# A change to a kernel

A Trainium2 kernel in Tile for eight cores. Each change is traced through the code before it is run; then its result is given, and at the end why.

## The inputs

From the reference program:

~~~python
kernel_name = 'mk_vit_tower_cls_d1_tok_img512_r4_8c1fb7'
~~~

The reference program's inputs, by name, type and shape, before any split over the cores:

~~~text
x: bfloat16 [32, 1, 128, 128]
cls_tok: bfloat16 [1, 1, 128]
L0_tok_W1_w: bfloat16 [128, 256]
L0_tok_W1_b: bfloat16 [128]
L0_tok_W1_sw: bfloat16 [128, 256]
L0_tok_W1_sb: bfloat16 [128]
L0_tok_W2_w: bfloat16 [128, 256]
L0_tok_W2_b: bfloat16 [128]
L0_tok_W2_sw: bfloat16 [128, 256]
L0_tok_W2_sb: bfloat16 [128]
L0_tok_W3_w: bfloat16 [128, 128]
L0_tok_W3_b: bfloat16 [128]
L0_tok_eps_in1: bfloat16 [256]
L0_tok_eps_out1: bfloat16 [128]
L0_tok_eps_in2: bfloat16 [256]
L0_tok_eps_out2: bfloat16 [128]
L0_attn_Wq: bfloat16 [128, 128]
L0_attn_bq: bfloat16 [128]
L0_attn_Wk: bfloat16 [128, 128]
L0_attn_bk: bfloat16 [128]
L0_attn_Wv: bfloat16 [128, 128]
L0_attn_bv: bfloat16 [128]
L0_attn_Wo: bfloat16 [128, 128]
L0_attn_bo: bfloat16 [128]
L0_attn_rel_k: bfloat16 [137, 16]
L0_attn_rel_v: bfloat16 [137, 16]
L0_ffn_Wr: bfloat16 [8, 128]
L0_ffn_br: bfloat16 [8]
L0_ffn_W1: bfloat16 [8, 128, 256]
L0_ffn_b1: bfloat16 [8, 256]
L0_ffn_W2: bfloat16 [8, 256, 128]
L0_ffn_b2: bfloat16 [8, 128]
~~~

## The kernel

This version passes the check below.

~~~python
import math
import ml_dtypes
import numpy as np
from concourse import bass, mybir
from concourse.libnrt import (
    PhysicalAddress,
    get_dma_mask_from_physical,
    logical_to_physical_core_id,
)
BF = mybir.dt.bfloat16
F32 = mybir.dt.float32
AF = mybir.ActivationFunctionType
OP = mybir.AluOpType
AX = mybir.AxisListType
B = 4
T = 65
N = B * T
H = 8
GS = (16, 16, 16, 12, 5)
G0 = (0, 16, 32, 48, 60)
QG = 16
NG = 5
SCALE = 1.0 / math.sqrt(128.0)
SAFE = 60.0
def input_shard_spec():
    return {"x": (("core_a", "core_b", "hbm"), None, None, None)}
def _np_consts():
    ident = np.eye(128)
    cen = np.eye(128) - 1.0 / 128
    mean = np.full((128, 128), 1.0 / 128)
    oneq = np.zeros((128, 4, 128))
    for j in range(4):
        oneq[:, j, 32 * j : 32 * j + 32] = 1
    hm = np.zeros((128, H, QG))
    for h in range(H):
        hm[h * 16 : h * 16 + 16, h] = 1.0
    par = np.zeros((128, 2))
    for p in range(128):
        par[p, (p // 16) % 2] = 1.0
    pos = np.arange(64, dtype=np.float32)[:, None]
    div = np.exp(np.arange(0, 128, 2, dtype=np.float32) * (-math.log(10000.0) / 128))
    ang = pos * div
    pe = np.stack([np.sin(ang), np.cos(ang)], axis=-1).reshape(64, 128)
    pet = np.concatenate([np.zeros((128, 1)), pe.T], axis=1)
    petl = pet - pet.astype(ml_dtypes.bfloat16).astype(np.float64)
    parts = [("ident", ident), ("cen", cen), ("mean", mean), ("pet", pet), ("petl", petl), ("par", par),
             ("oneq", oneq.reshape(128, 512)), ("hm", hm.reshape(128, H * QG))]
    cols, o = {}, 0
    for n, p in parts:
        cols[n] = (o, o + p.shape[1])
        o += p.shape[1]
    c = np.concatenate([p for _, p in parts], axis=1)
    return np.ascontiguousarray(c.astype(ml_dtypes.bfloat16)), cols
def _bc(ap, dim, n):
    a = [list(d) for d in ap.ap]
    a.insert(dim, [0, n])
    return bass.AP(ap.tensor, ap.offset, a)
def _dram(t, offset, dims):
    ap = t[:] if not isinstance(t, bass.AP) else t
    return bass.AP(ap.tensor, ap.offset + offset, [list(d) for d in dims])
def kernel(tc, ins, outs):
    nc = tc.nc
    I = {k.replace("L0_", ""): v for k, v in ins.items()}
    cst_np, ccol = _np_consts()
    cst_d = nc.inline_tensor(cst_np, name="cst_d")
    nck = cst_np.shape[1]
    out = outs[0]
    def flat(name):
        a = I[name]
        return a[tuple(slice(None) for _ in a.shape)]
    with (
        tc.sbuf_pool(name="sb", bufs=1) as sb,
        tc.sbuf_pool(name="rot", bufs=3) as rot,
        tc.psum_pool(name="psa", bufs=1) as psa,
        tc.psum_pool(name="ps", bufs=6) as psp,
        nc.allow_non_contiguous_dma(reason="small vectors as columns"),
    ):
        def psum(shape, name, dt=F32):
            return psp.tile(shape, dt, tag="ps", name=name)
        def t(shape, name, dt=BF):
            return sb.tile(shape, dt, name=name)
        every = t([T, 8, 512], "every")
        cst = t([128, nck], "cst")
        epc = t([128, 6], "epc")
        bsc = t([128, 4], "bsc")
        w1, w2, s1, s2 = (t([128, 256], n) for n in ("w1", "w2", "s1", "s2"))
        w3 = t([128, 128], "w3")
        xr = t([32, 2048], "xr")
        tokc = t([128, 2], "tokc")
        qkc = t([128, 4], "qkc")
        b1c = t([128, 8, 2], "b1c")
        wq, wk, wv, wo = (t([128, 128], n) for n in ("wq", "wk", "wv", "wo"))
        rk = t([65, 2, 16], "rk")
        rv = t([65, 65, 16], "rv")
        wrt = t([128, 8], "wrt")
        brr = t([T, 8], "brr")
        f1 = t([128, 8, 128, 2], "f1")
        f2 = t([128, 8, 2, 128], "f2")
        b2r = t([128, 128], "b2r")
        NP = 3 * T + 128
        hns = [t([128, NP], f"hn{i}") for i in range(2)]
        kT = t([128, NP], "kT")
        u = t([128, B, T], "u")
        comb = t([T, 160], "comb")
        rkt = t([128, 192], "rkt")
        eps5 = t([128, 1], "eps5", F32)
        tiny = t([128, 1], "tiny", F32)
        rvr = t([65, 65, H, 16], "rvr")
        def col(name, r=1):
            return _dram(flat(name), 0, [[1, 128], [128, r]])
        c0 = ccol["par"][1]
        sy, ac, gp = nc.sync, nc.scalar, nc.gpsimd
        PEE, ACE, DVE = mybir.EngineType.PE, mybir.EngineType.Activation, mybir.EngineType.DVE
        order = tc.manual_schedule(engines={PEE, ACE, DVE, mybir.EngineType.Pool})
        order.__enter__()
        wz = t([128, 512], "wz")
        nc.vector.memset(wz[:], 0.0)
        nc.vector.memset(b2r[:], 0.0)
        sy.dma_start(out=epc[:, 4:5], in_=col("tok_eps_out1"))
        ac.dma_start(out=epc[:, 5:6], in_=col("tok_eps_out2"))
        gp.dma_start(out=epc[:, 0:2], in_=col("tok_eps_in1", 2))
        ac.dma_start(out=epc[:, 2:4], in_=col("tok_eps_in2", 2))
        sy.dma_start(out=xr[:], in_=_dram(I["x"][:, :, :, :], 0, [[2048, 32], [1, 2048]]))
        sy.dma_start(out=cst[:, 0:c0], in_=cst_d[:, 0:c0])
        sy.dma_start(out=w1[:], in_=flat("tok_W1_w"))
        sy.dma_start(out=s1[:], in_=flat("tok_W1_sw"))
        sy.dma_start(out=w2[:], in_=flat("tok_W2_w"))
        sy.dma_start(out=s2[:], in_=flat("tok_W2_sw"))
        gp.dma_start(out=tokc[:, 0:1], in_=col("tok_W3_b"))
        gp.dma_start(out=tokc[:, 1:2], in_=_dram(I["cls_tok"][:, :, :], 0, [[1, 128], [1, 1]]))
        gp.dma_start(out=bsc[:, 0:1], in_=col("tok_W1_b"))
        gp.dma_start(out=bsc[:, 1:2], in_=col("tok_W1_sb"))
        gp.dma_start(out=bsc[:, 2:3], in_=col("tok_W2_b"))
        gp.dma_start(out=bsc[:, 3:4], in_=col("tok_W2_sb"))
        sy.dma_start(out=w3[:], in_=flat("tok_W3_w"))
        sy.dma_start(out=rk[:], in_=_dram(flat("attn_rel_k"), 64, [[16, 65], [65 * 16, 2], [1, 16]]))
        sy.dma_start(out=rv[:], in_=_dram(flat("attn_rel_v"), 64, [[16, 65], [16, 65], [1, 16]]))
        sy.dma_start(out=wq[:], in_=flat("attn_Wq"))
        sy.dma_start(out=wk[:], in_=flat("attn_Wk"))
        gp.dma_start(out=qkc[:, 0:1], in_=col("attn_bq"))
        sy.dma_start(out=cst[:, c0:nck], in_=cst_d[:, c0:nck])
        sy.dma_start(out=wv[:], in_=flat("attn_Wv"))
        sy.dma_start(out=wo[:], in_=flat("attn_Wo"))
        sy.dma_start(out=qkc[:, 2:3], in_=col("attn_bv"))
        sy.dma_start(out=qkc[:, 3:4], in_=col("attn_bo"))
        sy.dma_start(out=wrt[:], in_=_dram(flat("ffn_Wr"), 0, [[1, 128], [128, 8]]))
        sy.dma_start(out=brr[:], in_=_dram(flat("ffn_br"), 0, [[0, T], [1, 8]]))
        sy.dma_start(out=b1c[:], in_=_dram(flat("ffn_b1"), 0, [[2, 128], [256, 8], [1, 2]]))
        sy.dma_start(out=f1[:], in_=_dram(flat("ffn_W1"), 0, [[256, 128], [32768, 8], [1, 256]]))
        sy.dma_start(out=f2[:], in_=_dram(flat("ffn_W2"), 0, [[256, 128], [32768, 8], [1, 256]]))
        sy.dma_start(out=b2r[0:8, :], in_=flat("ffn_b2"))
        cc_ = lambda n: cst[:, ccol[n][0] : ccol[n][1]]
        ident, cen, mean, pet, petl = (cc_(n) for n in ("ident", "cen", "mean", "pet", "petl"))
        oneq = cc_("oneq").rearrange("p (j m) -> p j m", j=4)
        hm = cc_("hm").rearrange("p (h q) -> p h q", h=H)
        mm = nc.tensor.matmul
        ts = nc.vector.tensor_scalar
        tt = nc.vector.tensor_tensor
        stt = nc.vector.scalar_tensor_tensor
        act = nc.scalar.activation
        vcopy = nc.vector.tensor_copy
        def acc(o_, l_, r_, start=False, stop=False):
            mm(o_, l_, r_, start=start, stop=stop, skip_group_check=True)
        def warm(n, width=512):
            wp = psum([128, 512], nc.get_next_instruction_name().replace("-", "_"))
            for _ in range(n):
                mm(wp[:, 0:width], wz[:, 0:128], wz[:, 0:width], start=True, stop=True)
        warm(8)
        nc.scalar.preload_act_table_set("natural_log_exp_and_others")
        nc.vector.memset(eps5[:], 1e-5)
        nc.vector.memset(tiny[:], 1e-36)
        for z in (*hns, kT):
            nc.vector.memset(z[:, N:NP], 0.0)
        nc.vector.memset(rkt[:, 130:192], 0.0)
        sq = t([128, NP], "sq")
        ych = t([128, 2, NP], "ych")
        nc.vector.memset(sq[:, N:NP], 0.0)
        nc.vector.memset(ych[:, :, N:NP], 0.0)
        nc.vector.memset(u[:, :, 0:1], 0.0)
        nc.vector.memset(comb[:, 32:160], 0.0)
        ax = t([128, 6], "ax", F32)
        tt(out=ax[:], in0=epc[:], in1=epc[:], op=OP.mult)
        act(out=ax[:], in_=ax[:], func=AF.Ln, bias=tiny[:, 0:1])
        act(out=ax[:], in_=ax[:], func=AF.Exp, scale=-0.25)
        nc.scalar.preload_act_table(AF.Mish)
        xw = t([32, 8, 16, 16], "xw")
        fx = t([128, 6], "fx", F32)
        bn = t([128, 2], "bn", F32)
        diag = [t([128, 128], f"diag{i}") for i in range(2)]
        wn = [t([128, 2, 128], f"wn{i}") for i in range(2)]
        xT = t([128, 2, 256], "xT")
        vcopy(out=xw[:], in_=xr[:].rearrange("p (py wx px) -> p wx py px", wx=8, px=16))
        tt(out=fx[:], in0=ax[:], in1=epc[:], op=OP.mult)
        for i in range(2):
            ts(out=diag[i][:], in0=ident, scalar1=fx[:, 4 + i : 5 + i], scalar2=None, op0=OP.mult)
        xp = psum([128, 2, 8, 32], "xp", BF)
        for c in range(2):
            for wx in range(8):
                nc.tensor.transpose(
                    xp[:, c, wx, :], xw[:, wx, 8 * c : 8 * c + 8, :].rearrange("p a b -> p (a b)"),
                    ident[0:32, 0:32])
        tws = []
        for i, (w, s) in enumerate(((w1, s1), (w2, s2))):
            t1 = psum([128, 2, 128], f"t1_{i}")
            t2 = psum([128, 2, 128], f"t2_{i}")
            for c in range(2):
                mm(t1[:, c, :], w[:, c * 128 : c * 128 + 128], ident, start=c == 0, stop=c == 1)
            for c in range(2):
                mm(t2[:, c, :], s[:, c * 128 : c * 128 + 128], diag[i][:], start=c == 0, stop=c == 1)
            wt = t([128, 2, 128], f"wt{i}")
            nc.scalar.copy(out=wt[:], in_=t1[:])
            tws.append((wt, t2))
        vcopy(out=xT[:].rearrange("p c (bh wx) -> p c bh wx", wx=8), in_=xp[:].rearrange("p c wx bh -> p c bh wx"))
        w3t = t([128, 2, 128], "w3t")
        w3p = psum([128, 2, 128], "w3p")
        mm(w3p[:, 0, :], w3[:], cen, start=True, stop=False)
        mm(w3p[:, 1, :], w3[:], ident, start=False, stop=True)
        nc.scalar.copy(out=w3t[:], in_=w3p[:])
        def scaled(i):
            for c in range(2):
                stt(out=wn[i][:, c, :], in0=tws[i][1][:, c, :], scalar=fx[:, 2 * i + c : 2 * i + c + 1],
                    in1=tws[i][0][:, c, :], op0=OP.mult, op1=OP.add)
            stt(out=bn[:, i : i + 1], in0=bsc[:, 2 * i + 1 : 2 * i + 2], scalar=fx[:, 4 + i : 5 + i],
                in1=bsc[:, 2 * i : 2 * i + 1], op0=OP.mult, op1=OP.add)
        scaled(0)
        scaled(1)
        tokf = t([128, 2], "tokf", F32)
        gp.tensor_copy(out=tokf[:], in_=tokc[:])
        base = t([128, T], "base", F32)
        gp.tensor_scalar(out=base[:], in0=pet, scalar1=tokf[:, 0:1], scalar2=None, op0=OP.add)
        gp.tensor_tensor(out=base[:], in0=base[:], in1=petl, op=OP.add)
        gp.tensor_copy(out=base[:, 0:1], in_=tokf[:, 1:2])
        bases = [t([128, T], f"base{i}") for i in range(2)]
        gp.tensor_copy(out=bases[0][:], in_=base[:])
        gp.tensor_tensor(out=bases[1][:], in0=base[:], in1=bases[0][:], op=OP.subtract)
        rkr = t([65, 2, H, 16], "rkr")
        gp.tensor_copy(out=rkr[:], in_=_bc(rk[:], 2, H))
        for a0, a1 in ((49, 65),):
            gp.tensor_copy(out=rvr[:, a0:a1], in_=_bc(rv[:, a0:a1, :], 2, H))
        ycw = psa.tile([128, 512], F32, name="yc")
        yc = ycw[:, 0:N]
        yfw = psa.tile([128, 512], F32, name="yf")
        yf = yfw[:, 0:N]
        ycv = yc.rearrange("p (b t) -> p b t", b=B)
        yfv = yf.rearrange("p (b t) -> p b t", b=B)
        def idle(n, width=252):
            for _ in range(n):
                acc(yfw[:, N : N + width], wz[:, 0:128], wz[:, 0:width])
        gps = psum([128, 256], "gps")
        ips = psum([128, 256], "ips")
        for c in range(2):
            mm(gps[:], wn[0][:, c, :], xT[:, c, :], start=c == 0, stop=c == 1)
        for c in range(2):
            mm(ips[:], wn[1][:, c, :], xT[:, c, :], start=c == 0, stop=c == 1)
        for i in range(2):
            acc(ycv, cen, _bc(bases[i][:], 1, B), start=i == 0)
            acc(yfv, ident, _bc(bases[i][:], 1, B), start=i == 0)
        idle(2)
        gate = t([128, 256], "gate", F32)
        act(out=gate[:], in_=gps[:], func=AF.Mish, bias=bn[:, 0:1])
        nc.scalar.preload_act_table_set("natural_log_exp_and_others")
        stt(out=u[:, :, 1:T], in0=ips[:].rearrange("p (b l) -> p b l", b=B), scalar=bn[:, 1:2],
            in1=gate[:].rearrange("p (b l) -> p b l", b=B), op0=OP.add, op1=OP.mult)
        uf = u[:].rearrange("p b t -> p (b t)")
        acc(yc, w3t[:, 0, :], uf, stop=True)
        acc(yf, w3t[:, 1, :], uf)
        rkp = psum([128, 2, 65], "rkp")
        for i in range(2):
            mm(rkp[:, i, :], rkr[:, i].rearrange("p h d -> p (h d)"), ident[0:65, 0:65], start=i == 0, stop=i == 1)
        qkf = t([128, 4], "qkf", F32)
        parf = t([128, 2], "parf", F32)
        b1f = t([128, 16], "b1f", F32)
        wos = t([128, 1], "wos", F32)
        wop = t([128, 2, 2, 128], "wop")
        bof = t([128, 2], "bof", F32)
        bob = t([128, 1], "bob")
        ycb = t([128, N], "ycb")
        amax = t([128, 3], "amax", F32)
        qp = psum([128, N], "qp")
        kp = psum([128, N], "kp")
        sq0 = t([128, N], "sq0")
        lnv = t([128, N], "lnv", F32)
        rs0 = t([128, N], "rs0", F32)
        act(out=sq0[:], in_=yc, func=AF.Square)
        vp0 = psum([128, N], "var0")
        mm(vp0[:], mean, sq0[:], start=True, stop=True)
        vcopy(out=ycb[:], in_=yc)
        act(out=lnv[:], in_=vp0[:], func=AF.Ln, bias=eps5[:, 0:1])
        mm(qp[:], wq[:], ycb[:], start=True, stop=True)
        mm(kp[:], wk[:], ycb[:], start=True, stop=True)
        act(out=rs0[:], in_=lnv[:], func=AF.Exp, scale=-0.5)
        nc.scalar.copy(out=rkt[:, 0:130].rearrange("p (a b) -> p a b", a=2), in_=rkp[:])
        vcopy(out=qkf[:, 0:1], in_=qkc[:, 0:1])
        kpc = t([128, N], "kpc", F32)
        vcopy(out=kpc[:], in_=kp[:])
        idle(11)
        qn = t([128, N], "qn", F32)
        qb = t([128, B, T], "qb")
        qbf = qb[:].rearrange("p b t -> p (b t)")
        tt(out=qn[:], in0=qp[:], in1=rs0[:], op=OP.mult)
        ts(out=qbf, in0=qn[:], scalar1=qkf[:, 0:1], scalar2=None, op0=OP.add)
        gp.tensor_tensor(out=kT[:, 0:N], in0=kpc[:], in1=rs0[:], op=OP.mult)
        hn = hns[0]
        gp.tensor_tensor(out=hn[:, 0:N], in0=ycb[:], in1=rs0[:], op=OP.mult)
        for a0, a1 in ((33, 49), (17, 33), (5, 17), (0, 5)):
            gp.tensor_copy(out=rvr[:, a0:a1], in_=_bc(rv[:, a0:a1, :], 2, H))
        gp.memset(every[0:1, 0, 0:2], 0.0)
        qms, sps = [], []
        def mkq(g):
            n, q0 = GS[g], G0[g]
            qm = t([128, B, H, n], f"qm{g}")
            tt(out=qm[:], in0=_bc(qb[:, :, q0 : q0 + n], 2, H), in1=_bc(hm[:, :, 0:n], 1, B), op=OP.mult)
            qms.append(qm)
        mkq(0)
        mkq(1)
        nc.vector.tensor_reduce(out=amax[:, 2:3], in_=rkt[:, 0:130], axis=AX.X, op=OP.max, apply_absolute_value=True)
        for i, a in enumerate((qbf, kT[:, 0:N])):
            nc.vector.tensor_reduce(out=amax[:, i : i + 1], in_=a, axis=AX.X, op=OP.max, apply_absolute_value=True)
        bnd = t([128, 1], "bnd")
        stt(out=bnd[:], in0=amax[:, 1:2], scalar=amax[:, 2:3], in1=amax[:, 0:1], op0=OP.add, op1=OP.mult)
        for g in range(2, NG):
            mkq(g)
        v = t([T, B, 128], "v")
        for g in range(NG):
            t0, n = G0[g], GS[g]
            if g == 2:
                bp = psum([128, H], "bp")
                mm(bp[:], _bc(bnd[:], 1, 128)[:, :, 0], hm[:, :, 0], start=True, stop=True)
                top_b = t([1, 1], "top_b", F32)
                nc.vector.tensor_reduce(out=top_b[:], in_=bp[0:1], axis=AX.X, op=OP.max)
                flag = t([1, 1], "flag", mybir.dt.int32)
                ts(out=flag[:], in0=top_b[:], scalar1=SAFE / SCALE, scalar2=None, op0=OP.is_gt)
            qm = qms[g]
            if g == 2:
                vp = psum([128, B, 128], "vp")
                for b in range(B):
                    acc(vp[:, b, :], hn[:, b * T : b * T + 128], wv[:], start=b == 0, stop=b == B - 1)
            sp = psum([128, B, H, n], f"s{g}")
            for b in range(B):
                acc(sp[:, b], kT[:, b * T : b * T + 128], qm[:, b], start=b == 0)
            spv = sp[:].rearrange("p b h q -> p (b h) q")
            qmv = qm[:].rearrange("p b h q -> p (b h) q")
            for j in range(n):
                tk = t0 + j
                acc(spv[:, :, j], rkt[:, 64 - tk : 192 - tk], qmv[:, :, j], stop=j == n - 1)
            sps.append(sp)
        unsafe = nc.vector.value_load(flag[0:1, 0:1], min_val=0, max_val=1)
        F = B * H * QG
        with tc.If(unsafe == 1):
            sc = t([96, NG, F], "sc", F32)
            sx = t([96, NG * F], "sx", F32)
            mx = t([96, NG * F // 32], "mx", F32)
            mq = t([32, NG * F // 32], "mq", F32)
            nc.vector.memset(sc[:], -3e38)
            for g in range(NG):
                vcopy(out=sc[0:T, g, 0 : B * H * GS[g]], in_=sps[g][0:T].rearrange("p b h q -> p (b h q)"))
            nc.vector.transpose(out=sx[:], in_=sc[:].rearrange("p g f -> p (g f)"))
            nc.vector.reduce_max(out=mx[:], in_=sx[:].rearrange("p (k c) -> p k c", c=32), axis=AX.X)
            for q in (32, 64):
                vcopy(out=mq[:], in_=mx[q : q + 32])
                tt(out=mx[0:32], in0=mx[0:32], in1=mq[:], op=OP.max)
            vcopy(out=sx[0:32].rearrange("p (k c) -> p k c", c=32), in_=_bc(mx[0:32], 2, 32))
            mb = t([96, NG, F], "mb", F32)
            nc.vector.transpose(out=mb[0:32].rearrange("p g f -> p (g f)"), in_=sx[0:32])
            for q in (32, 64):
                vcopy(out=mb[q : q + 32], in_=mb[0:32])
            for g in range(NG):
                tt(out=sps[g][0:T].rearrange("p b h q -> p (b h q)"), in0=sc[0:T, g, 0 : B * H * GS[g]],
                   in1=mb[0:T, g, 0 : B * H * GS[g]], op=OP.subtract)
        vcopy(out=parf[:], in_=cc_("par"))
        vcopy(out=b1f[:], in_=b1c[:].rearrange("p e c -> p (e c)"))
        nc.vector.reduce_sum(out=wos[:], in_=wo[:], axis=AX.X)
        ts(out=wos[:], in0=wos[:], scalar1=-1.0 / 128, scalar2=None, op0=OP.mult)
        for p in range(2):
            ts(out=wop[:, 0, p, :], in0=wo[:], scalar1=wos[:, 0:1], scalar2=parf[:, p : p + 1],
               op0=OP.add, op1=OP.mult)
            ts(out=wop[:, 1, p, :], in0=wo[:], scalar1=parf[:, p : p + 1], scalar2=None, op0=OP.mult)
        vcopy(out=v[:], in_=vp[0:T])
        vcopy(out=qkf[:, 2:4], in_=qkc[:, 2:4])
        xs = t([128, 2, B, T], "xs")
        prs = [t([T, B, H, GS[g]], f"p{g}") for g in range(NG)]
        sus, rcs = [], []
        def expo(g):
            act(out=prs[g][:], in_=sps[g][0:T], func=AF.Exp, scale=SCALE)
        def sums(g):
            su = psum([128, B, 2, GS[g]], f"su{g}")
            prv = prs[g][:].rearrange("p b (j hh) q -> p j b hh q", hh=2)
            for j in range(4):
                acc(su[:], oneq[0:T, j], prv[:, j], start=j == 0, stop=j == 3)
            lr = rot.tile([128, B, 2, QG], F32, tag="lr", name=f"lr{g}")[:, :, :, 0 : GS[g]]
            act(out=lr, in_=su[:], func=AF.Ln)
            rc = rot.tile([128, B, 2, QG], F32, tag="rc", name=f"rc{g}")[:, :, :, 0 : GS[g]]
            act(out=rc, in_=lr, func=AF.Exp, scale=-1.0)
            rcs.append(rc)
        def project(g):
            q_ = slice(G0[g], G0[g] + GS[g])
            for k, y_ in ((0, ycv), (1, yfv)):
                for p in range(2):
                    acc(y_[:, :, q_], wop[:, k, p, :], xs[:, p, :, q_], stop=k == 0 and p == 1 and g == NG - 1)
        for g in range(3):
            expo(g)
        sums(0)
        for g in range(NG):
            t0, n, pr = G0[g], GS[g], prs[g]
            if g + 3 < NG:
                expo(g + 3)
            if g + 1 < NG:
                sums(g + 1)
            xx = psum([128, B, H, n], f"x{g}")
            for b in range(B):
                acc(xx[:, b], v[:, b, :], pr[:, b], start=b == 0)
            xxv = xx[:].rearrange("p b h q -> p (b h) q")
            prq = pr[:].rearrange("p b h q -> p (b h) q")
            for j in range(n):
                acc(xxv[:, :, j], rvr[:, 64 - t0 - j].rearrange("p h d -> p (h d)"), prq[:, :, j],
                    stop=j == n - 1)
            if g > 0:
                project(g - 1)
            rc = rcs[g]
            put = lambda q_: xs[q_, :, :, t0 : t0 + n].rearrange("p hh b q -> p b hh q")
            nd = 4
            if g in (1, 3):
                nd = 3
                xq = rot.tile([128, B, 2, QG], BF, tag="xq", name=f"xq{g}")
                q_ = slice(96, 128)
                nc.scalar.copy(out=xq[q_, :, :, 0:n], in_=xx[q_, :, 6:8, :])
                nc.gpsimd.tensor_tensor(out=put(q_), in0=xq[q_, :, :, 0:n], in1=rc[q_], op=OP.mult)
            for j in range(nd):
                q_ = slice(32 * j, 32 * j + 32)
                tt(out=put(q_), in0=xx[q_, :, 2 * j : 2 * j + 2, :], in1=rc[q_], op=OP.mult)
            if g == 1:
                bop = psum([128, 2], "bop")
                acc(bop[:, 0:1], wo[:], qkc[:, 2:3], start=True)
                tt(out=bof[:, 0:1], in0=bop[:, 0:1], in1=qkf[:, 3:4], op=OP.add)
                vcopy(out=bob[:], in_=bof[:, 0:1])
            if g == 2:
                acc(bop[:, 1:2], cen, bob[:], stop=True)
                vcopy(out=bof[:, 1:2], in_=bop[:, 1:2])
        idle(5)
        project(NG - 1)
        idle(4)
        act(out=sq[:, 0:N], in_=yc, func=AF.Square, bias=bof[:, 1:2])
        ts(out=ych[:, 0, 0:N], in0=yc, scalar1=bof[:, 1:2], scalar2=None, op0=OP.add)
        stt(out=ych[:, 1, 0:N], in0=yc, scalar=bof[:, 1:2], in1=ych[:, 0, 0:N], op0=OP.add, op1=OP.subtract)
        vp = psum([128, N], "var1")
        mm(vp[:], mean, sq[:, 0:N], start=True, stop=True)
        rp = psum([128, B, 9], "rp")
        for b in range(B):
            acc(rp[:, b, 8:9], sq[:, b * T : b * T + 128], mean[:, 0:1], start=b == 0)
        idle(5)
        act(out=lnv[:], in_=vp[:], func=AF.Ln, bias=eps5[:, 0:1])
        rst = t([T, B, 1], "rst", F32)
        act(out=rst[:], in_=rp[0:T, :, 8:9], func=AF.Ln, bias=eps5[0:T, 0:1])
        rs = t([128, N], "rs", F32)
        act(out=rs[:], in_=lnv[:], func=AF.Exp, scale=-0.5)
        act(out=rst[:], in_=rst[:], func=AF.Exp, scale=-0.5)
        nc.scalar.preload_act_table_set("gelu_and_others")
        for i in range(2):
            for b in range(B):
                acc(rp[:, b, 0:8], ych[:, i, b * T : b * T + 128], wrt[:], stop=i == 1 and b == 3)
        idle(4)
        xf = hns[1]
        stt(out=xf[:, 0:N], in0=yc, scalar=bof[:, 1:2], in1=rs[:], op0=OP.add, op1=OP.mult)
        lg = t([T, B, 8], "lg", F32)
        tt(out=lg[:], in0=rp[0:T, :, 0:8], in1=rst[:].to_broadcast([T, B, 8]), op=OP.mult)
        tt(out=lg[:], in0=lg[:], in1=_bc(brr[:], 1, B), op=OP.add)
        top = t([T, B, 8], "top", F32)
        for b in range(B):
            nc.vector.max(out=top[:, b, :], in_=lg[:, b, :])
        bc8 = lambda a: a.to_broadcast([T, B, 8])
        ex = t([T, B, 8], "ex", F32)
        tt(out=ex[:], in0=lg[:], in1=bc8(top[:, :, 0:1]), op=OP.subtract)
        msk = t([T, B, 8], "msk", F32)
        tt(out=msk[:], in0=lg[:], in1=bc8(top[:, :, 1:2]), op=OP.is_ge)
        ges = {}
        def up(e, mid=None):
            ge = t([128, 2, N], f"ge{e}")
            for c in range(2):
                hp = psum([128, N], f"h{e}_{c}")
                mm(hp[:], f1[:, e, :, c], xf[:, 0:N], start=True, stop=True)
                act(out=ge[:, c, :], in_=hp[:], func=AF.Gelu, bias=b1f[:, 2 * e + c : 2 * e + c + 1])
                if mid is not None and c == 0:
                    mid()
            ges[e] = ge
        def up_tanh():
            act(out=th[:], in_=ex[:], func=AF.Tanh, scale=0.5)
        th = t([T, B, 8], "th", F32)
        up(0, up_tanh)
        de = t([T, B, 8], "de", F32)
        ts(out=de[:], in0=th[:], scalar1=-1.0, scalar2=1.0, op0=OP.mult, op1=OP.add)
        nc.vector.reciprocal(out=de[:], in_=de[:])
        stt(out=ex[:], in0=th[:], scalar=1.0, in1=de[:], op0=OP.add, op1=OP.mult)
        es = t([T, B, 1], "es", F32)
        nc.vector.reduce_sum(out=es[:, :, 0], in_=ex[:], axis=AX.X)
        tt(out=ex[:], in0=ex[:], in1=msk[:], op=OP.mult)
        nc.vector.reciprocal(out=es[:], in_=es[:])
        cv = comb[:, 0:32].rearrange("p (b e) -> p b e", b=B)
        tt(out=cv, in0=ex[:], in1=bc8(es[:]), op=OP.mult)
        gws = {}
        def gate_of(e):
            cb = psum([128, N], f"cb{e}")
            for b in range(B):
                acc(cb[:, b * T : b * T + T], _bc(comb[:, b * 8 + e : b * 8 + e + 1], 1, 128)[:, :, 0],
                    ident[0:T, 0:T], start=b == 0, stop=b == 3)
            return cb
        def gated(e):
            cb = gate_of(e)
            gw = t([128, 2, N], f"gw{e}")
            if e in (2, 4):
                cbs = t([128, N], f"cbs{e}")
                nc.scalar.copy(out=cbs[:], in_=cb[:])
                gp.tensor_tensor(out=gw[:], in0=_bc(cbs[:], 1, 2), in1=ges[e][:], op=OP.mult)
            elif e < 7:
                tt(out=gw[:], in0=_bc(cb[:], 1, 2), in1=ges[e][:], op=OP.mult)
            else:
                for c in range(2):
                    tt(out=gw[:, c, :], in0=cb[:], in1=ges[e][:, c, :], op=OP.mult)
            gws[e] = gw
        NCM = 5
        yt = [ycw[0:T, 0:256].rearrange("p (j d) -> p j d", j=2)]
        def down(e):
            gw = gws[e]
            for c in range(2):
                if e < NCM:
                    acc(yf, f2[:, e, c, :], gw[:, c, :])
                else:
                    for j in range(4):
                        acc(yt[j // 2][:, j % 2, :], gw[:, c, j::4], f2[:, e, c, :],
                            start=e == NCM and c == 0 and j % 2 == 0, stop=e == 7 and c == 1 and j % 2 == 1)
        def start_yo():
            for j in range(4):
                acc(yt[j // 2][:, j % 2, :], yo[:, j::4], ident)
        for e in (1, 2, 3):
            up(e)
        idle(8)
        cp = psum([128, B, T], "cp")
        combT = t([128, B, T], "combT")
        gated(0)
        gated(2)
        gated(1)
        up(4)
        idle(2)
        gated(3)
        down(0)
        up(5)
        gated(4)
        for b in range(B):
            acc(cp[:, b, :], comb[:, b * 8 : b * 8 + 128], ident[0:T, 0:T], start=b == 0, stop=b == 3)
        vcopy(out=combT[:], in_=cp[:])
        down(1)
        up(6)
        gated(5)
        down(2)
        acc(yfv, b2r[:], combT[:])
        down(3)
        up(7)
        gated(6)
        down(4)
        yo = t([128, N], "yo")
        act(out=yo[:], in_=yf, func=AF.Identity, bias=bof[:, 0:1])
        gated(7)
        yt.append(psum([T, 2, 128], "yt1"))
        down(5)
        start_yo()
        down(6)
        down(7)
        mine = t([T, 4, 128], "mine")
        vcopy(out=mine[:, 0:2], in_=yt[0])
        nc.scalar.copy(out=mine[:, 2:4], in_=yt[1][:])
        order.__exit__(None, None, None)
        with tc.collective(replica_groups=[list(range(8))], shared_outs=[every[:]], sems=1) as cc:
            (recv,) = cc.sems
            for arm in tc.SwitchCoreId([mybir.EngineType.Pool, mybir.EngineType.SP], n=512):
                lg_id = arm.logical
                rank = lg_id % 8
                dst = logical_to_physical_core_id(lg_id - rank, arm.node_id_4, trn_type="TRN2")
                pa = PhysicalAddress.from_phys(dst)
                mask = get_dma_mask_from_physical(arm.pa.phys, dst)
                cc.remote_dma(
                    every[:, rank, :], mine[:].rearrange("p j d -> p (j d)"), remote_sem=recv,
                    pid=pa.pnc, routing_id=pa.rid, dma_engine_mask=mask)
                if rank == 0:
                    tot = 0
                    for r in range(8):
                        sp_ = logical_to_physical_core_id(lg_id + r, arm.node_id_4, trn_type="TRN2")
                        tot += bin(get_dma_mask_from_physical(sp_, dst)).count("1")
                    cc.wait_inc(recv, tot, acquire=[every[:]])
                    nc.sync.dma_start(
                        out=out[:, :, :].flatten().rearrange("(r p f) -> p r f", r=8, p=T), in_=every[:])
~~~

## The check

Each version is built for the chip and then run in the instruction-level simulator with its race detector on. The run must end, and the outputs must be finite and agree with the reference within bounds. A version can fail by a data race, a semaphore race, a deadlock, NaN or inf, wrong values, a read of memory that it has not written, or a refusal by the build. The simulator fills memory that was never written with NaN and refuses most reads of bytes that still belong to an earlier tile. Tile gives a tile its slot at its first write; tiles of one tag take their slots in the order in which the code first writes them, while other ready work may be reordered; a deadlock over slots is found when the kernel is built.

## Change 1, to the kernel above

~~~diff
--- before.py
+++ after.py
@@ -291,8 +291,24 @@
         act(out=rs0[:], in_=lnv[:], func=AF.Exp, scale=-0.5)
         nc.scalar.copy(out=rkt[:, 0:130].rearrange("p (a b) -> p a b", a=2), in_=rkp[:])
         vcopy(out=qkf[:, 0:1], in_=qkc[:, 0:1])
+        nc.vector.tensor_reduce(out=amax[:, 2:3], in_=rkp[:].rearrange("p a b -> p (a b)"), axis=AX.X, op=OP.max,
+                                apply_absolute_value=True)
+        nc.vector.reduce_sum(out=wos[:], in_=wo[:], axis=AX.X)
         kpc = t([128, N], "kpc", F32)
         vcopy(out=kpc[:], in_=kp[:])
+        side = ycw[:, N : N + 16]
+        acc(side[:, 0:1], wo[:], qkc[:, 2:3])
+        woc = t([128, 128], "woc")
+        nc.scalar.copy(out=parf[:], in_=cc_("par"))
+        nc.scalar.copy(out=qkf[:, 3:4], in_=qkc[:, 3:4])
+        nc.scalar.mul(wos[:], wos[:], -1.0 / 128)
+        act(out=woc[:], in_=wo[:], func=AF.Identity, bias=wos[:, 0:1])
+        act(out=bof[:, 0:1], in_=side[:, 0:1], func=AF.Identity, bias=qkf[:, 3:4])
+        nc.scalar.copy(out=bob[:], in_=bof[:, 0:1])
+        for p in range(2):
+            act(out=wop[:, 0, p, :], in_=woc[:], func=AF.Copy, scale=parf[:, p : p + 1])
+            act(out=wop[:, 1, p, :], in_=wo[:], func=AF.Copy, scale=parf[:, p : p + 1])
+        nc.scalar.copy(out=b1f[:], in_=b1c[:].rearrange("p e c -> p (e c)"))
         idle(11)
         qn = t([128, N], "qn", F32)
         qb = t([128, B, T], "qb")
@@ -311,30 +327,15 @@
             qm = t([128, B, H, n], f"qm{g}")
             tt(out=qm[:], in0=_bc(qb[:, :, q0 : q0 + n], 2, H), in1=_bc(hm[:, :, 0:n], 1, B), op=OP.mult)
             qms.append(qm)
-        mkq(0)
-        mkq(1)
-        nc.vector.tensor_reduce(out=amax[:, 2:3], in_=rkt[:, 0:130], axis=AX.X, op=OP.max, apply_absolute_value=True)
-        for i, a in enumerate((qbf, kT[:, 0:N])):
-            nc.vector.tensor_reduce(out=amax[:, i : i + 1], in_=a, axis=AX.X, op=OP.max, apply_absolute_value=True)
-        bnd = t([128, 1], "bnd")
-        stt(out=bnd[:], in0=amax[:, 1:2], scalar=amax[:, 2:3], in1=amax[:, 0:1], op0=OP.add, op1=OP.mult)
-        for g in range(2, NG):
-            mkq(g)
         v = t([T, B, 128], "v")
-        for g in range(NG):
+        def scores(g):
             t0, n = G0[g], GS[g]
-            if g == 2:
-                bp = psum([128, H], "bp")
-                mm(bp[:], _bc(bnd[:], 1, 128)[:, :, 0], hm[:, :, 0], start=True, stop=True)
-                top_b = t([1, 1], "top_b", F32)
-                nc.vector.tensor_reduce(out=top_b[:], in_=bp[0:1], axis=AX.X, op=OP.max)
-                flag = t([1, 1], "flag", mybir.dt.int32)
-                ts(out=flag[:], in0=top_b[:], scalar1=SAFE / SCALE, scalar2=None, op0=OP.is_gt)
             qm = qms[g]
             if g == 2:
                 vp = psum([128, B, 128], "vp")
                 for b in range(B):
                     acc(vp[:, b, :], hn[:, b * T : b * T + 128], wv[:], start=b == 0, stop=b == B - 1)
+                nc.scalar.copy(out=v[:], in_=vp[0:T])
             sp = psum([128, B, H, n], f"s{g}")
             for b in range(B):
                 acc(sp[:, b], kT[:, b * T : b * T + 128], qm[:, b], start=b == 0)
@@ -344,7 +345,26 @@
                 tk = t0 + j
                 acc(spv[:, :, j], rkt[:, 64 - tk : 192 - tk], qmv[:, :, j], stop=j == n - 1)
             sps.append(sp)
+        mkq(0)
+        scores(0)
+        acc(side[:, 1:2], cen, bob[:])
+        nc.scalar.copy(out=bof[:, 1:2], in_=side[:, 1:2])
+        for i, a in enumerate((qbf, kT[:, 0:N])):
+            nc.vector.tensor_reduce(out=amax[:, i : i + 1], in_=a, axis=AX.X, op=OP.max, apply_absolute_value=True)
+        bnd = t([128, 1], "bnd")
+        stt(out=bnd[:], in0=amax[:, 1:2], scalar=amax[:, 2:3], in1=amax[:, 0:1], op0=OP.add, op1=OP.mult)
+        idle(2)
+        acc(side[:, 8:16], _bc(bnd[:], 1, 128)[:, :, 0], hm[:, :, 0])
+        mkq(1)
+        top_b = t([1, 1], "top_b", F32)
+        nc.vector.tensor_reduce(out=top_b[:], in_=side[0:1, 8:16], axis=AX.X, op=OP.max)
+        flag = t([1, 1], "flag", mybir.dt.int32)
+        ts(out=flag[:], in0=top_b[:], scalar1=SAFE / SCALE, scalar2=None, op0=OP.is_gt)
         unsafe = nc.vector.value_load(flag[0:1, 0:1], min_val=0, max_val=1)
+        for g in range(2, NG):
+            mkq(g)
+        for g in range(1, NG):
+            scores(g)
         F = B * H * QG
         with tc.If(unsafe == 1):
             sc = t([96, NG, F], "sc", F32)
@@ -367,16 +387,6 @@
             for g in range(NG):
                 tt(out=sps[g][0:T].rearrange("p b h q -> p (b h q)"), in0=sc[0:T, g, 0 : B * H * GS[g]],
                    in1=mb[0:T, g, 0 : B * H * GS[g]], op=OP.subtract)
-        vcopy(out=parf[:], in_=cc_("par"))
-        vcopy(out=b1f[:], in_=b1c[:].rearrange("p e c -> p (e c)"))
-        nc.vector.reduce_sum(out=wos[:], in_=wo[:], axis=AX.X)
-        ts(out=wos[:], in0=wos[:], scalar1=-1.0 / 128, scalar2=None, op0=OP.mult)
-        for p in range(2):
-            ts(out=wop[:, 0, p, :], in0=wo[:], scalar1=wos[:, 0:1], scalar2=parf[:, p : p + 1],
-               op0=OP.add, op1=OP.mult)
-            ts(out=wop[:, 1, p, :], in0=wo[:], scalar1=parf[:, p : p + 1], scalar2=None, op0=OP.mult)
-        vcopy(out=v[:], in_=vp[0:T])
-        vcopy(out=qkf[:, 2:4], in_=qkc[:, 2:4])
         xs = t([128, 2, B, T], "xs")
         prs = [t([T, B, H, GS[g]], f"p{g}") for g in range(NG)]
         sus, rcs = [], []
@@ -397,13 +407,11 @@
             for k, y_ in ((0, ycv), (1, yfv)):
                 for p in range(2):
                     acc(y_[:, :, q_], wop[:, k, p, :], xs[:, p, :, q_], stop=k == 0 and p == 1 and g == NG - 1)
-        for g in range(3):
+        for g in range(NG):
             expo(g)
         sums(0)
         for g in range(NG):
             t0, n, pr = G0[g], GS[g], prs[g]
-            if g + 3 < NG:
-                expo(g + 3)
             if g + 1 < NG:
                 sums(g + 1)
             xx = psum([128, B, H, n], f"x{g}")
@@ -414,8 +422,8 @@
             for j in range(n):
                 acc(xxv[:, :, j], rvr[:, 64 - t0 - j].rearrange("p h d -> p (h d)"), prq[:, :, j],
                     stop=j == n - 1)
-            if g > 0:
-                project(g - 1)
+            if g > 1:
+                project(g - 2)
             rc = rcs[g]
             put = lambda q_: xs[q_, :, :, t0 : t0 + n].rearrange("p hh b q -> p b hh q")
             nd = 4
@@ -428,15 +436,8 @@
             for j in range(nd):
                 q_ = slice(32 * j, 32 * j + 32)
                 tt(out=put(q_), in0=xx[q_, :, 2 * j : 2 * j + 2, :], in1=rc[q_], op=OP.mult)
-            if g == 1:
-                bop = psum([128, 2], "bop")
-                acc(bop[:, 0:1], wo[:], qkc[:, 2:3], start=True)
-                tt(out=bof[:, 0:1], in0=bop[:, 0:1], in1=qkf[:, 3:4], op=OP.add)
-                vcopy(out=bob[:], in_=bof[:, 0:1])
-            if g == 2:
-                acc(bop[:, 1:2], cen, bob[:], stop=True)
-                vcopy(out=bof[:, 1:2], in_=bop[:, 1:2])
-        idle(5)
+        idle(4)
+        project(NG - 2)
         project(NG - 1)
         idle(4)
         act(out=sq[:, 0:N], in_=yc, func=AF.Square, bias=bof[:, 1:2])
@@ -506,7 +507,7 @@
         def gated(e):
             cb = gate_of(e)
             gw = t([128, 2, N], f"gw{e}")
-            if e in (2, 4):
+            if e == 2:
                 cbs = t([128, N], f"cbs{e}")
                 nc.scalar.copy(out=cbs[:], in_=cb[:])
                 gp.tensor_tensor(out=gw[:], in0=_bc(cbs[:], 1, 2), in1=ges[e][:], op=OP.mult)
@@ -516,7 +517,7 @@
                 for c in range(2):
                     tt(out=gw[:, c, :], in0=cb[:], in1=ges[e][:, c, :], op=OP.mult)
             gws[e] = gw
-        NCM = 5
+        NCM = 6
         yt = [ycw[0:T, 0:256].rearrange("p (j d) -> p j d", j=2)]
         def down(e):
             gw = gws[e]
@@ -539,30 +540,29 @@
         gated(2)
         gated(1)
         up(4)
-        idle(2)
         gated(3)
         down(0)
         up(5)
-        gated(4)
         for b in range(B):
             acc(cp[:, b, :], comb[:, b * 8 : b * 8 + 128], ident[0:T, 0:T], start=b == 0, stop=b == 3)
         vcopy(out=combT[:], in_=cp[:])
         down(1)
         up(6)
-        gated(5)
+        gated(4)
+        down(3)
+        up(7)
         down(2)
         acc(yfv, b2r[:], combT[:])
-        down(3)
-        up(7)
+        gated(5)
+        down(4)
         gated(6)
-        down(4)
+        down(5)
         yo = t([128, N], "yo")
         act(out=yo[:], in_=yf, func=AF.Identity, bias=bof[:, 0:1])
         gated(7)
         yt.append(psum([T, 2, 128], "yt1"))
-        down(5)
+        down(6)
         start_yo()
-        down(6)
         down(7)
         mine = t([T, 4, 128], "mine")
         vcopy(out=mine[:, 0:2], in_=yt[0])
~~~

### Trace

1. The diff, hunk by hunk.
 - After `kp`: DVE reduces `rkp` (PSUM) into `amax[:, 2:3]` and `wo` into `wos`. A view `side = ycw[:, N : N + 16]` takes columns 260 to 275 of the `yc` bank. PE writes `side[:, 0:1]`. ACT now makes `parf`, `qkf[:, 3:4]`, `wos`, the new `woc`, `bof[:, 0:1]`, `bob`, `wop` and `b1f`.
 - The score loop becomes `scores(g)`, with the copy to `v` on ACT. `bp` disappears and uses `side[:, 8:16]` instead.
 - The new order is `mkq(0)`, `scores(0)`, bound, `mkq(1)`, `value_load`, `mkq(2..4)`, `scores(1..4)`.
 - The DVE setup after the `If` is removed.
 - All five `expo` come first; `project` lags by two; `bop` is gone.
 - `gated(4)` moves from Pool to DVE, `NCM` becomes 6, and the tail is reordered.

2. Does `side` disturb `yc`, or read stale sums? The bank was opened by `acc(ycv, cen, ..., start=i == 0)`. M is 128, so that `start` clears the written bits of the whole 2 KiB bank on all four quadrants, as the Trainium skill's PSUM page states. Columns 260, 261 and 268 to 275 are then clear. Each is written exactly once with `start=False`: columns `0:1`, `1:2` and `8:16` of `side`. Each write therefore overwrites and sets its bits. No `start` reaches this bank until `yt`, so the bits of columns 0 to 259 stay set and `project` continues to accumulate.

3. Can two engines meet in that bank? PE writes `side[:, 1:2]`, ACT copies it into `bof[:, 1:2]`, PE writes `side[:, 8:16]`, and DVE reads `side[0:1, 8:16]`. All are accesses of one tile, `ycw`, whose same-bank pairs across engines are serialized by the dependency tracking. The same tracking covers `rkp`, now read by both ACT (`rkt`) and DVE (`amax`). Those dependencies follow code order, so they add no cycle.

4. Who writes each moved value before its first read?
 - `parf`: ACT from `cc_("par")`, which lies inside `cst[:, 0:c0]` because `c0 = ccol["par"][1]`.
 - `qkf[:, 3:4]`: ACT from `qkc[:, 3:4]`, filled by its DMA. Column 2 is no longer written, and nothing reads it; the matmul uses `qkc[:, 2:3]`.
 - `wos`: the DVE sum, then the ACT multiply by -1/128, then the bias of `woc`.
 - `bof[:, 0:1]`: `side[:, 0:1]` plus `qkf[:, 3:4]`; then `bob`; then `cen` times `bob` gives `bof[:, 1:2]`. The formula is the old one.
 - `v`: ACT copies `vp[0:T]` inside `scores(2)`, before the x loop.
 Every read has its writer under the same name.

5. Do the values of `wop` change? Formerly `(wo + wos) * par` was rounded once to bf16. Now `woc` is rounded to bf16 and then multiplied by 0 or 1, which adds no rounding. The operands are legal: the Trainium skill's ScalarE page gives ACTIVATE a scale and a bias as immediates or per-partition pointers, and `parf` and `wos` are fp32 `[128, 1]`. `woc` costs 256 bytes per partition and `cbs4` goes away, so space closes at once.

6. PSUM slots in the attention part, six of tag `ps`. By first write: `gps`, `ips`, `rkp`, `var0`, `qp`, `kp` hold all six. Then come `s0`, `s1`, `vp`, `s2`, `s3`, `s4`. `s0` and `s1` take slots of `gps` and `ips`, read by Mish and the `u` instruction. `vp`, `s2`, `s3`, `s4` need `rkp`, `var0`, `qp`, `kp`, whose readers (`rkt`, `amax`, `lnv`, `qn`, `kpc`) are all earlier in code. Six are then live: five scores and `vp`. `su0` needs a seventh tile: `vp` is released by the ACT copy to `v`, which stands ahead of every `expo`. Next `su1`, `x0`, `su2`, `x1`, `su3` take the slots that the five `expo` release. `x2` needs `su0`, freed by its Ln, already queued. The slots close here.

7. Could the engine queues cross? PE: `side[:, 0:1]`, `idle(11)`, `s0`, `side[:, 1:2]`, `idle(2)`, `side[:, 8:16]`, then `s1`. DVE: `qn`, `qb`, `mkq(0)`, reductions, `bnd`, `mkq(1)`, `top_b`, `flag`, load, `mkq(2..4)`, `If`. ACT: the setup copies, with `bof[:, 0:1]` waiting for PE, then `bof[:, 1:2]`, then `v`. PE's `s0` waits for `qm0`, Pool's `kT` and ACT's `rkt`; all three precede any ACT wait on `s0`. `kT` needs `kpc` and `rs0`, both earlier. No edge points backwards.

8. Does `scores` as a function break names? It assigns `vp` and `sp` locally and uses `vp` only in the `g == 2` branch. `hn`, `v`, `qms`, `sps` are bound before the first call. `qms[0]` exists at `scores(0)`, and all five exist before `scores(1)`. The list `sps` is filled in order 0 to 4, before the `If` indexes it. The `If` still comes before all `expo`, so its subtraction lands first.

9. `project`: loop trips 2, 3, 4 run projects 0, 1, 2; the two after the loop run 3 and 4. Each group runs once, and `xs` for it is written earlier. `rc` rotates over three buffers: `rc3`, made at trip 2, replaces `rc0`, consumed at trip 0; `rc4` at trip 3 replaces `rc1`, consumed by DVE and Pool at trip 1. Closed.

10. Tail. `down` runs 0, 1, 3, 2, 4, 5 into `yf`, because all are below `NCM = 6`; `b2r` is added in between, and `yo` reads `yf` after `down(5)`. Then `down(6)` opens `yt`: `start` fires for e 6, c 0, j 0 in `ycw` and j 2 in `yt1`; j 1 and j 3 find clear bits and overwrite. `start_yo` now follows and accumulates; e 7, c 1 stops. Had `start_yo` stayed ahead of `down(6)`, it would have been wiped; it does not. All readers of `yc`, the last being `xf`, come earlier.

11. Are the gates ready? The gate order is 0, 2, 1, 3, 4, 5, 6, 7, each after its `up` and before its `down`. `gated(4)` on DVE takes one PSUM input (`cb`) and one SBUF input, within the one-PSUM-input rule on the Trainium skill's PSUM page. Each `h`, `cb` and `cp` tile is released by the consumer written right after it, so six slots suffice, with `yt1` held to the end.

12. Weighing: no step ended in a fault. The riskiest new access is `side` within the live `yc` bank; it is closed by the single `start` of `acc(ycv, ...)`, one write per column, and tracking within the one tile `ycw`. The forecast is that the version passes, with some doubt left for the builder's handling of the relocated register load.

Verdict before the run: it passes the check (chance of passing: 84 in 100).

### Result

The version passed the check.

## Why change 1 passed

A near version read memory that it had not written, or went out of bounds:

~~~text
concourse.bass_interp.WorkerFailure: Worker process crashed during simulation: 1 (exit code 1), 2 (exit code 1), 3 (exit code 1), 4 (exit code 1), 5 (exit code 1), 6 (exit code 1), 7 (exit code 1), 8 (exit code 1)
Worker 1 raised RuntimeError: Attempt to read data for sbuf tensor qkc_117 (id: 17) accessed memory that's partially uninitialized
(The other workers' errors are in this exception's `raised`, and on stderr.)
~~~

From that version to this one:

~~~diff
--- before.py
+++ after.py
@@ -291,5 +291,5 @@
         act(out=rs0[:], in_=lnv[:], func=AF.Exp, scale=-0.5)
         nc.scalar.copy(out=rkt[:, 0:130].rearrange("p (a b) -> p a b", a=2), in_=rkp[:])
-        vcopy(out=qkf[:], in_=qkc[:])
+        vcopy(out=qkf[:, 0:1], in_=qkc[:, 0:1])
         nc.vector.tensor_reduce(out=amax[:, 2:3], in_=rkp[:].rearrange("p a b -> p (a b)"), axis=AX.X, op=OP.max,
                                 apply_absolute_value=True)
@@ -301,4 +301,5 @@
         woc = t([128, 128], "woc")
         nc.scalar.copy(out=parf[:], in_=cc_("par"))
+        nc.scalar.copy(out=qkf[:, 3:4], in_=qkc[:, 3:4])
         nc.scalar.mul(wos[:], wos[:], -1.0 / 128)
         act(out=woc[:], in_=wo[:], func=AF.Identity, bias=wos[:, 0:1])
~~~

`qkc` is a `[128, 4]` tile, but its loads fill only columns 0, 2 and 3: `out=qkc[:, 0:1]`, `out=qkc[:, 2:3]` and `out=qkc[:, 3:4]`. No printed line writes column 1. The place that could most easily have broken is therefore the move of the `qkf` fill to new lines. The near version differs in `vcopy(out=qkf[:], in_=qkc[:])`, which reads all four columns, and its run stopped on `sbuf tensor qkc_117` as partially uninitialized. The change keeps `vcopy(out=qkf[:, 0:1], in_=qkc[:, 0:1])` and adds `nc.scalar.copy(out=qkf[:, 3:4], in_=qkc[:, 3:4])`; each reads one loaded column. The rule, that memory never written may as a rule not be read, comes from the check and the message; which column is empty comes from the code.

The other new risk, `side` in the `yc` bank, holds because its columns 260, 261 and 268 to 275 had their bits cleared by the one `start=i == 0` and each is written once afterwards. By the rule that step 2 uses, a matmul then overwrites there. The later readers, `bof` and `top_b`, touch only those columns.

On a chip. No chip run of this version is shown, and a pass in the simulator leaves that open.

The trace in hindsight. The forecast was right. Step 4 decided the point that the near version shows: it traced `qkf[:, 3:4]` to `qkc[:, 3:4]`, "filled by its DMA", and noted that column 2 of `qkf` is no longer written and not read. It did not say that column 1 of `qkc` has no writer, which is why a wider copy fails.

Step 6 says "`su0` needs a seventh tile", and recounted, `s0`, `s1`, `vp`, `s2`, `s3`, `s4` are six and `su0` is indeed the seventh. Step 2's columns recount correctly from `N` = 260. Step 5 is loose in one shape: the tile `parf` is `[128, 2]`, and `[128, 1]` is the shape of the slice `parf[:, p : p + 1]` that is passed. 

The pass settles the doubt left in step 12 about the relocated `value_load`: it built and ran.

To carry over. When a change splits or moves a copy out of a tile filled by several column loads, list which columns have a writer and compare them with the exact slice that the new copy reads.
